# A change to a kernel

A Trainium2 kernel in raw Bass. Each change is traced through the code before it is run; then its result is given, and at the end why.

## The inputs

From the reference program:

~~~python
kernel_name = 'mk_adaln_attn_ffn_d1_seqx_r4_ed4c62'
~~~

The reference program's inputs, by name, type and shape:

~~~text
x: float32 [128, 64, 1024]
itok_B_0_15: int32 [128]
L0_cond_weights: float32 [16, 64, 64]
L0_attn_Wqkv: float32 [1024, 768]
L0_attn_bqkv: float32 [768]
L0_attn_Wo: float32 [256, 1024]
L0_attn_bo: float32 [1024]
L0_cond2_weight: float32 [16, 1024, 1024]
L0_ffn_W: float32 [1024, 1024]
L0_ffn_b: float32 [1024]
L0_ffn_A: float32 [64, 1024]
L0_ffn_B: float32 [1024, 64]
L0_ffn_gate_w: float32 [4, 1024]
L0_ffn_gate_b: float32 [4]
~~~

## The kernel

This version passes the check below. Parts that the changes do not touch are left out, as marked.

~~~python
from contextlib import ExitStack
import concourse.bass as bass
from concourse import mybir
F32, F16, I32 = mybir.dt.float32, mybir.dt.float16, mybir.dt.int32
ALU = mybir.AluOpType
ACT = mybir.ActivationFunctionType
AX = mybir.AxisListType
P = 128
S = 64
T = 1024
K = T // P
DH = 256
NC = 16
R = 64
RANKS = (8, 16, 32, 64)
G4 = len(RANKS)
RG = R + G4
BT = K * S
PT2 = 2 * BT
GR = 2 * PT2
RING = 4
PART = 2
STAGE = 2
UNIT = PART * T
TS = 4
PIECES = ((0, T), (T, T + T // 2), (T + T // 2, 2 * T))
NPC = len(PIECES)
SX = 16.0
SZ = 4.0
SC = 16.0
SW = 256.0
SP = 256.0
SU = 32.0
SO = SZ * SU
SQ = SZ * SC
EXP_SCALE = 1.0 / (SQ * SQ * DH ** 0.5)
MASKED = -1.0e30
B_QK, B_V, B_O, B_F, NBIAS = 0, 4, 6, 14, 22
def wait(eng, sem, i, a, b):
    if isinstance(i, int):
        if a * i + b > 0:
            eng.wait_ge(sem, a * i + b)
    else:
        assert a + b > 0, "the first looped step would wait for nothing: peel it"
        eng.wait_ge(sem, a * i + b)
def build(nc, NB, x_in, ids_in, wc_in, wqkv_in, wo_in, w2_in, w_in, ag_in, bl_in, bias_in, gb_in, out, x1, ws):
    NP = NB // 2
    GA = NP // 2
    IA = GA // 2
    NSL, GB, IB = NP, GA, IA
    assert GA % RING == 0 and NB <= P
    HALF, NLOAD = NB // 2, NC + 1
    UNITS_A, UNITS = NC * TS, NC * TS + K // PART
    assert UNITS_A == NP
    FA = 8 * GA
    ctx = ExitStack()
    with ctx:
        def sb(name, shape, dt):
            return ctx.enter_context(nc.sbuf_tensor(name, shape, dt))
        def sem(name):
            return ctx.enter_context(nc.semaphore(name))
# ... lines 62 to 70 left out
        NQ = 3 * DH
# ... lines 72 to 129 left out
        def carve(rows_, n):
            taken[0] += n
            assert taken[0] <= 2 * K * P
            return scratch[0:rows_, taken[0] - n:taken[0]]
# ... lines 134 to 152 left out
        E_, CNT, ONE, UPTO, USED = (per_c[:, n:n + 1] for n in range(5))
        START = [per_c[:, 5 + n:6 + n] for n in range(2)]
        VALID = [per_c[:, 7 + n:8 + n] for n in range(2)]
        KEY = [per_c[:, 9 + n:10 + n] for n in range(2)]
        AT = [per_c[:, 11 + n:12 + n] for n in range(2)]
        late = sb("late", [1, 2], F32)
        order = sb("order", [1, NB + NSL + 3 * NLOAD + 2], I32)
        SRC, NEED, COND, STREAM, AFTER = 0, NB, NB + NSL, NB + NSL + NLOAD, NB + NSL + 2 * NLOAD
        BEGIN = AFTER + NLOAD
        S_OWN, S_SLOT, S_COUNT, S_KEYS, S_SEGMENTS = 3, 10, 11, 23, 31
        bank = [ctx.enter_context(nc.psum_tensor(f"bank{n}", [P, 512], F32)) for n in range(8)]
# ... lines 164 to 210 left out
        NCH = len(chunks)
        s_chunk = [sem(f"chunk{n}_loaded") for n in range(NCH)]
        def unit_halves(q, final):
            if final is not None:
                return [wf[:, h * K * T + final * UNIT:h * K * T + (final + 1) * UNIT] for h in range(2)]
            return [split_w[:, q % 2, h, :] for h in range(2)]
        def group_cols(g, lo=0, n=GR):
            return xr[:, bass.ds((g % RING) * GR + lo, n)]
        def batch_view(i, q, b):
            v = group_cols(2 * i + q // 2, (q % 2) * PT2 + b * BT, BT)
            return v.rearrange("p (k s) -> p k s", k=K)
        def split_view(q, b, half):
            return xs[:, q % 2, :, half * P + b * S:half * P + (b + 1) * S]
        def chunk_view(g, m):
            return group_cols(g).rearrange("p (b k s) -> p b k s", b=4, k=K)[:, :, m, :]
        def group_before(i, u):
            if u == 1:
                return i, 0
            return None if isinstance(i, int) and i == 0 else (i - 1, 1)
        def out_share(q, n, last):
            if last and q >= 2:
                return [] if q == 2 else [2 * n, 2 * n + 1]
            return [4 * (q % 2) + n]
        def x_ready(eng, i, q, phase_b):
            u = (q // 2) % 2
            n = q // 4
            if phase_b:
                wait(eng, s_x[u], i, 64, 16 * IA + 64 * (n + 1))
            elif isinstance(i, int) and i == 0 and q == 0:
                eng.wait_ge(s_x_first, 16)
            else:
                wait(eng, s_x[u], i, 16, 16 * (n + 1))
        block = ctx.enter_context(nc.Block())
        @block.sync
        def _(sp):
            def load_x(i, u):
                sp.dma_start(group_cols(2 * i + u), x_in[bass.ds(2 * i + u, 1), :, :].rearrange("a p n -> (a p) n")
                             ).then_inc(s_x[u], 16)
            def load_mix(i, q):
                n = q % 4
                wait(sp, s_wcl, i, 4, q - 3)
                sp.sem_inc(s_turn_sp, 1)
                for b in range(2):
                    e = sp.value_load(idr_i[0:1, bass.ds(8 * i + 2 * q + b, 1)], min_val=0, max_val=NC - 1)
                    dst = wcf[b * S:(b + 1) * S, n, :].rearrange("p (t d) -> p t d", t=2)[:, :, b * S:(b + 1) * S]
                    src = wc_in[bass.ds(e, 1), :, :, :].rearrange("a c t d -> (a c) t d")
                    sp.dma_start(dst, src).then_inc(s_wc[n], 16)
            def load_chunk(n):
                src, dst, _, _ = chunks[n]
                sp.dma_start(dst, src).then_inc(s_chunk[n], 16)
            def store_x1(i, u):
                wait(sp, s_res, i, 16, 8 * (u + 1))
                sp.sem_inc(s_turn_sp, 1)
                sp.dma_start(x1[bass.ds(4 * (2 * i + u), 4), :, :].rearrange("b p n -> p b n"),
                             group_cols(2 * i + u).rearrange("p (b n) -> p b n", b=4)).then_inc(s_st[u], 16)
            def load_unit(i, q):
                if isinstance(i, int) and 4 * i + q >= UNITS_A:
                    n = 4 * i + q - UNITS_A
                    src = w_in[:, n * UNIT:(n + 1) * UNIT]
                else:
                    src = w2_in[bass.ds(i, 1), :, q * UNIT:(q + 1) * UNIT].rearrange("a p n -> (a p) n")
                sp.dma_start(stage[:, q % 2, :], src).then_inc(s_unit[q % 2], 16)
            def store_unit(i, q):
                dst = ws[bass.ds(i, 1), :, q, :, :].rearrange("a p h n -> (a p) h n")
                sp.dma_start(dst, split_w[:, q % 2, :, :]).then_inc(s_us[q % 2], 16)
            def unit_turn(i, q):
                wait(sp, s_wul, i, 4 * NPC, NPC * (q - 1))
                sp.sem_inc(s_turn_sp, 1)
                if q < 2:
                    store_unit(i - 1, q + 2)
                else:
                    store_unit(i, q - 2)
                load_unit(i, q)
            def batches(i, u):
                return [sp.value_load(order[0:1, bass.ds(SRC + 4 * (2 * i + u) + b, 1)], min_val=0, max_val=NB - 1)
                        for b in range(4)]
# ... lines 287 to 310 left out
            def body(i, first=False, last=False):
                for u in range(2):
# ... lines 313 to 318 left out
                    for j in range(2):
                        q = 2 * u + j
                        if not (last and q >= 2):
                            load_mix(i, q + 2)
                    here = (i, 2) if u == 0 else (i + 1, 0)
                    unit_turn(*here)
                    if u == 1:
# ... lines 326 to 338 left out
            def load_slots(i, u, rs):
                for b, r in enumerate(rs):
                    sp.dma_start(group_cols(2 * i + u, b * BT, BT),
                                 x1[bass.ds(r, 1), :, :].rearrange("a p n -> (a p) n")).then_inc(s_x[u], 16)
            def store_out(i, u):
                rs = batches(i, u)
                wait(sp, s_res, i, 16, FA + 8 * (u + 1))
                sp.sem_inc(s_turn_sp, 1)
                for b, r in enumerate(rs):
                    sp.dma_start(out[bass.ds(r, 1), :, :].rearrange("a p n -> (a p) n"),
                                 group_cols(2 * i + u, b * BT, BT)).then_inc(s_out[u], 16)
# ... lines 350 to 431 left out
        def _(act):
            Copy, Iden = ACT.Copy, ACT.Identity
            def x_hi(i, q, phase_b=False):
                x_ready(act, i, q, phase_b)
                for b in range(2):
                    last = nc.scalar.activation(split_view(q, b, 0), batch_view(i, q, b), Copy, scale=SX)
                last.then_inc(s_xh, 1)
            def mix_hi(i, q):
                wait(act, s_wc[q % 4], i, 32, 32 * (q // 4 + 1))
                wait(act, s_u, i, 4, q - 1)
                nc.scalar.activation(wch[:, q % 2, :], wcf[:, q % 4, :], Copy, scale=SC).then_inc(s_wch, 1)
            def chunk_hi(n):
                _, src, hi, _ = chunks[n]
                act.wait_ge(s_chunk[n], 16)
                nc.scalar.activation(hi, src, Copy, scale=SW).then_inc(s_wh, 1)
# ... lines 447 to 455 left out
            def unit_hi(i, q, pieces, final=None):
                for c in pieces:
                    if c == 0:
                        wait(act, s_unit[q % 2], i, 32, 16 * (q // 2) + 16)
                        if final is None:
                            wait(act, s_us[q % 2], i, 32, 16 * (q // 2))
                    lo, hi = PIECES[c]
                    nc.scalar.activation(unit_halves(q, final)[0][:, lo:hi], stage[:, q % 2, lo:hi], Copy,
                                         scale=SW).then_inc(s_wuh, 1)
            def out_chunks(i, u, ms, phase_b=False):
                n0 = FA if phase_b else 0
                b0 = B_F if phase_b else B_O
                for m in ms:
                    x_ready(act, i, 2 * u + 1, phase_b)
                    split = (NP if phase_b else 0) + 2 * u + 2
                    wait(act, s_xl, i, 4, split)
                    ring = chunk_view(2 * i + u, m)
                    nc.scalar.activation(ring, ring, Iden, bias=bias[:, b0 + m:b0 + m + 1]).then_inc(s_ft, 1)
            def z_hi(i, q):
                wait(act, s_z, i, 4, q + 1)
                for h in range(2):
                    e = nc.scalar.activation(zh[:, q % 2, h * 384:(h + 1) * 384], zps[q % 2][h][:, 0:384], Copy,
                                             scale=SZ / (SX * SW))
                e.then_inc(s_zh, 1)
            def a_step(i, q, last=False):
                u, j = q // 2, q % 2
                before = group_before(i, u)
                def oo(n):
                    if before:
                        out_chunks(*before, out_share(q, n, last))
                unit_hi(i, q, (0, 1))
                wait(act, s_qk, i, 4, q + 1)
                for c in range(4):
                    e = nc.scalar.activation(qkh[:, c, :], qkps[:, c * P:(c + 1) * P], Iden, bias=biasq[:, c:c + 1])
                e.then_inc(s_qkh, 1)
                if not (last and q == 3):
                    mix_hi(i, q + 1)
                unit_hi(i, q, (2,))
                oo(0)
                wait(act, s_sm, i, 4, q + 1)
                nc.scalar.activation(ex[:, :], sm[:, :], ACT.Exp, bias=soft[:, 0:1], scale=-1.0,
                                     accum_out=soft[:, 1:2]).then_inc(s_e, 1)
                if not (last and q >= 2):
                    x_hi(i, q + 2)
                oo(1)
                wait(act, s_t, i, 4, q + 1)
                nc.scalar.copy(pth[:, :], chps[:, 0:P]).then_inc(s_pth, 1)
                oo(2)
                wait(act, s_u, i, 4, q + 1)
                nc.scalar.activation(uh[:, :], chps[:, 0:P], Copy, scale=SU / (SC * SP)).then_inc(s_uh, 1)
                if not (last and q == 3):
                    z_hi(i, q + 1)
                oo(3)
                wait(act, s_o, i, 4, q + 1)
                for c in range(2):
                    e = nc.scalar.activation(oh[:, u, c, j * P:(j + 1) * P], chps[:, c * P:(c + 1) * P], Iden,
                                             bias=biasq[:, 4 + c:5 + c])
                e.then_inc(s_oh, 1)
            def a_body(i, last=False):
                for q in range(4):
                    a_step(i, q, last)
            act.wait_ge(s_bias, 16)
            nc.scalar.activation(biasq[:, 0:4], bias[:, B_QK:B_QK + 4], Copy, scale=SQ).then_inc(s_bq, 1)
            nc.scalar.activation(biasq[:, 4:6], bias[:, B_V:B_V + 2], Copy, scale=SO).then_inc(s_bq, 1)
            act.wait_ge(s_bq, 2)
            z_hi(0, 0)
            for q in range(4):
                a_step(0, q)
                if q == 1:
                    chunk_hi(K + 2)
                    chunk_hi(K + 3)
            with act.Fori(1, IA - 1) as i:
                a_body(i)
            a_body(IA - 1, last=True)
            last_g = group_cols(GA - 1).rearrange("p (b n) -> p b n", b=4)
            def store_half(h):
                act.wait_ge(s_res, FA - 4 + 4 * h)
                n = slice(h * BT // 2, (h + 1) * BT // 2)
                act.dma_start(x1[NB - 4:NB, :, n].rearrange("b p n -> p b n"), last_g[:, :, n]).then_inc(s_last, 16)
            act.sem_inc(s_last, 1)
            out_chunks(IA - 1, 1, range(6))
            store_half(0)
            out_chunks(IA - 1, 1, range(6, K))
            store_half(1)
            def y_set(i, q, t):
                wait(act, s_c2, i, 16, 4 * q + t + 1 + TS)
                wait(act, s_yf, i, 16, 4 * q + t - 1)
                src = c2ps[t][:, :].rearrange("p (m h n) -> p m h n", m=2, h=2)
                nc.scalar.activation(tt[:, t % 2, :, :], src[:, :, 1, :], Copy, scale=1.0 / SW).then_inc(s_tt, 1)
                wait(act, s_yf, i, 16, 4 * q + t + 1)
                nc.scalar.copy(yh[:, q // 2, 2 * t:2 * t + 2, (q % 2) * P:(q % 2 + 1) * P], yf[:, t % 2, :, :]
                               ).then_inc(s_yh, 1)
            def gate_copy(i, q):
                wait(act, s_g, i, 4, q + 1)
                wait(act, s_gs, i, 4, q)
                nc.scalar.copy(gt[:, :], gps[:, RG:2 * RG]).then_inc(s_gt, 1)
            def gate_exp(i, u):
                wait(act, s_dd, i, 2, u + 1)
                nc.scalar.activation(ee[:, :, :], dd[:, :, :], ACT.Exp).then_inc(s_ee, 1)
            def middle_copy(i, u):
                wait(act, s_mt, i, 2, u + 1)
                nc.scalar.copy(mT[:, :], mtps).then_inc(s_mT, 1)
            def b_step(i, q, first=False, last=False):
                u, j = q // 2, q % 2
                pi, pu = (i, 0) if u == 1 else (i - 1, 1)
                y_set(i, q, 0)
                if q > 0:
                    gate_copy(i, q - 1)
                elif not first:
                    gate_copy(i - 1, 3)
                before = not (first and u == 0)
                if j == 0 and before:
                    gate_exp(pi, pu)
                if first and q < 2:
                    if q == 0:
                        for n in range(2):
                            act.wait_ge(s_us[n], 16 + 16 * UNITS_A // 2)
                    unit_hi(IA, 2 * q, range(NPC), 2 * q)
                y_set(i, q, 1)
                if first and q < 2:
                    unit_hi(IA, 2 * q + 1, range(NPC), 2 * q + 1)
                if not (last and q == 3):
                    x_hi(i, q + 1, phase_b=True)
                y_set(i, q, 2)
                y_set(i, q, 3)
                if j == 0 and before:
                    middle_copy(pi, pu)
                if before:
                    out_chunks(pi, pu, range(4 * j, 4 * j + 4), phase_b=True)
            def b_body(i, first=False, last=False):
                for q in range(4):
                    b_step(i, q, first, last)
            x_hi(0, 0, phase_b=True)
            b_body(0, first=True)
            with act.Fori(1, IB - 1) as i:
                b_body(i)
            b_body(IB - 1, last=True)
            gate_copy(IB - 1, 3)
            gate_exp(IB - 1, 1)
            middle_copy(IB - 1, 1)
            out_chunks(IB - 1, 1, range(K), phase_b=True)
        @block.vector
        def _(dve):
            v = nc.vector
            v.memset(wcf[:, :, :], 0.0).then_inc(s_zero, 1)
            for a in range(2):
                for b in range(2):
                    v.memset(mask[a * S:(a + 1) * S, b * S:(b + 1) * S], 0.0 if a == b else MASKED).then_inc(s_zero, 1)
            done = [0]
            def link(ins):
                done[0] += 1
                ins.then_inc(s_sort, 1)
                dve.wait_ge(s_sort, done[0])
            dve.wait_ge(s_ids, 32)
            dve.wait_ge(s_cst, 9)
            dve.wait_ge(s_zero, 5)
            link(v.tensor_copy(cols[0:NB, 2:3], idc_i[0:NB, :]))
            link(v.tensor_copy(idr[0:NB, :], idr_i[0:NB, :]))
            link(v.tensor_scalar(own[0:NB, :], iota_e[0:NB, :], cols[0:NB, 2:3], None, ALU.is_equal))
            link(v.tensor_scalar(same[0:NB, :], idr[0:NB, :], cols[0:NB, 2:3], None, ALU.is_equal))
            link(v.tensor_tensor(same[0:NB, :], same[0:NB, :], lower[0:NB, :], ALU.mult))
            link(v.tensor_scalar(idr[0:NB, :], idr[0:NB, :], cols[0:NB, 2:3], None, ALU.is_lt))
            link(v.tensor_tensor_reduce(out=idr[0:NB, :], in0=idr[0:NB, :], in1=same[0:NB, :], scale=1.0, scalar=0.0,
                                        op0=ALU.add, op1=ALU.add, accum_out=place[0:NB, :]))
            link(v.tensor_scalar(cols[0:NB, 1:2], place[0:NB, :], float(HALF), -float(NB - 1), ALU.is_ge, ALU.mult))
            link(v.scalar_tensor_tensor(out=place[0:NB, :], in0=place[0:NB, :], scalar=2.0, in1=cols[0:NB, 1:2],
                                        op0=ALU.mult, op1=ALU.add))
            link(v.tensor_scalar(hot[0:NB, :], iota_s[0:NB, :], place[0:NB, :], None, ALU.is_equal))
            assert done[0] == S_SLOT
            def count_conditions():
                dve.wait_ge(s_sp, 1)
                link(v.tensor_copy(CNT, trps[0:NC, 0:1]))
                assert done[0] == S_COUNT
            def find_segments():
                dve.wait_ge(s_sp, 2)
                link(v.tensor_copy(UPTO, trps[0:NC, 0:1]))
                link(v.tensor_tensor(START[0], UPTO, CNT, ALU.subtract))
                link(v.tensor_scalar(USED, CNT, 1.0, None, ALU.min))
                link(v.tensor_scalar(START[1], START[0], float(HALF), 0.0, ALU.subtract, ALU.max))
                link(v.tensor_scalar(VALID[0], START[0], float(HALF), USED, ALU.is_lt, ALU.mult))
                link(v.tensor_scalar(VALID[1], UPTO, float(HALF), USED, ALU.is_gt, ALU.mult))
                big = float(4 * NB)
                for u in range(2):
                    link(v.tensor_scalar(KEY[u], START[u], 2.0, big + u, ALU.mult, ALU.add))
                    link(v.scalar_tensor_tensor(out=KEY[u], in0=VALID[u], scalar=-big, in1=KEY[u], op0=ALU.mult,
                                                op1=ALU.add))
                    link(v.tensor_scalar(diag[:, u * NC:(u + 1) * NC], ident[0:NC, 0:NC], KEY[u], None, ALU.mult))
                assert done[0] == S_KEYS
            def order_segments():
                dve.wait_ge(s_sp, 3)
                for u in range(2):
                    link(v.tensor_scalar(less[:, :], trps[0:NC, 0:2 * NC], KEY[u], None, ALU.is_lt))
                    link(v.reduce_sum(AT[u], less[:, :], axis=AX.X))
                    link(v.tensor_scalar(load_hot[u], iota_s[0:NC, 0:NLOAD], AT[u], VALID[u], ALU.is_equal, ALU.mult))
                    link(v.tensor_scalar(begun[u], iota_s[0:NC, 0:NSL], START[u], VALID[u], ALU.is_ge, ALU.mult))
                assert done[0] == S_SEGMENTS
            def take_rows():
                dve.wait_ge(s_sp, 4)
                link(v.tensor_copy(rows[:, :], trps[0:1, 0:NB + 4 * NLOAD + NSL]))
            def write_order():
                n = NB + 4 * NLOAD
                link(v.tensor_copy(order[0:1, SRC:SRC + NB], rows[:, 0:NB]))
                link(v.tensor_copy(order[0:1, NEED:NEED + NSL], rows[:, n:n + NSL]))
                conds, streams, starts, valid = (rows[:, NB + r * NLOAD:NB + (r + 1) * NLOAD] for r in range(4))
                link(v.tensor_copy(order[0:1, COND:COND + NLOAD], conds))
                link(v.tensor_copy(order[0:1, STREAM:STREAM + NLOAD], streams))
                link(v.scalar_tensor_tensor(out=starts, in0=valid, scalar=-float(NSL), in1=starts, op0=ALU.mult,
                                            op1=ALU.add))
                link(v.tensor_scalar(order[0:1, AFTER:AFTER + NLOAD], starts, float(NSL), None, ALU.add))
                link(v.tensor_tensor(late[:, :], rows[:, 0:2], rows[:, 2:4], ALU.max))
                link(v.tensor_tensor(late[:, 0:1], late[:, 0:1], late[:, 1:2], ALU.max))
                for n, (each, least) in enumerate(((16, 16 * (IA - 1)), (32, 1))):
                    link(v.tensor_scalar(late[:, 1:2], late[:, 0:1], float(NB - 8), float(each), ALU.is_ge, ALU.mult))
                    last = v.tensor_scalar(order[0:1, BEGIN + n:BEGIN + n + 1], late[:, 1:2], float(least), None, ALU.add)
                    if n == 0:
                        link(last)
                last.then_inc(s_order, 1)
            def unit_lo(i, q, pieces, final=None):
                for c in pieces:
                    wait(dve, s_wuh, i, 4 * NPC, NPC * q + c + 1)
                    lo, hi = PIECES[c]
                    high, low = unit_halves(q, final)
                    v.scalar_tensor_tensor(out=low[:, lo:hi], in0=stage[:, q % 2, lo:hi], scalar=SW,
                                           in1=high[:, lo:hi], op0=ALU.mult, op1=ALU.subtract).then_inc(s_wul, 1)
            def x_lo(i, q, b, phase_b=False):
                x_ready(dve, i, q, phase_b)
                wait(dve, s_xh, i, 4, (NP if phase_b else 0) + q + 1)
                e = v.scalar_tensor_tensor(out=split_view(q, b, 1), in0=batch_view(i, q, b), scalar=SX,
                                           in1=split_view(q, b, 0), op0=ALU.mult, op1=ALU.subtract)
                if b == 1:
                    e.then_inc(s_xl, 1)
            def mix_lo(i, q):
                wait(dve, s_wch, i, 4, q + 1)
                v.scalar_tensor_tensor(out=wcl[:, q % 2, :], in0=wcf[:, q % 4, :], scalar=SC, in1=wch[:, q % 2, :],
                                       op0=ALU.mult, op1=ALU.subtract).then_inc(s_wcl, 1)
            def chunk_lo(n):
                _, src, hi, lo = chunks[n]
                dve.wait_ge(s_wh, n + 1)
                v.scalar_tensor_tensor(out=lo, in0=src, scalar=SW, in1=hi, op0=ALU.mult,
                                       op1=ALU.subtract).then_inc(s_wl, 1)
# ... lines 696 to 707 left out
            for n in (K, K + 1):
                chunk_lo(n)
            def residual(i, u, ms, phase_b=False):
                n0 = FA if phase_b else 0
                for m in ms:
                    wait(dve, s_ft, i, 16, n0 + 8 * u + m + 1)
                    wait(dve, s_f, i, 16, n0 + 8 * u + m + 1)
                    ring = chunk_view(2 * i + u, m)
                    if phase_b:
                        cross = fps[m % 2][:, 2 * P:4 * P].rearrange("p (b s) -> p b s", b=4)
                        v.scalar_tensor_tensor(out=ring, in0=cross, scalar=1.0 / (SX * SW), in1=ring,
                                               op0=ALU.mult, op1=ALU.add).then_inc(s_fs, 1)
                        wait(dve, s_fs, i, 16, 8 * u + m + 1)
                    src, scale = (fps, 1.0 / (SX * SW)) if phase_b else (wops, 1.0 / (SO * SW))
                    v.scalar_tensor_tensor(out=ring, in0=src[m % 2][:, 0:2 * P].rearrange("p (b s) -> p b s", b=4),
                                           scalar=scale, in1=ring, op0=ALU.mult, op1=ALU.add).then_inc(s_res, 1)
            def z_lo(i, q):
                wait(dve, s_zh, i, 4, q + 1)
                for h in range(2):
                    c = slice(h * 384, (h + 1) * 384)
                    e = v.scalar_tensor_tensor(out=zl[:, q % 2, c], in0=zps[q % 2][h][:, 0:384],
                                               scalar=SZ / (SX * SW), in1=zh[:, q % 2, c], op0=ALU.mult,
                                               op1=ALU.subtract)
                e.then_inc(s_zl, 1)
            def a_step(i, q, last=False):
                u, j = q // 2, q % 2
                before = group_before(i, u)
                def oo(n):
                    if before:
                        residual(*before, out_share(q, n, last))
                unit_lo(i, q, (0, 1))
                wait(dve, s_qkh, i, 4, q + 1)
# ... lines 740 to 767 left out
                                       op0=ALU.mult, op1=ALU.subtract).then_inc(s_ul, 1)
                if not (last and q == 3):
                    z_lo(i, q + 1)
                oo(3)
                wait(dve, s_oh, i, 4, q + 1)
                for c in range(2):
                    e = v.scalar_tensor_tensor(out=ol[:, u, c, j * P:(j + 1) * P], in0=chps[:, c * P:(c + 1) * P],
                                               scalar=biasq[:, 4 + c:5 + c], in1=oh[:, u, c, j * P:(j + 1) * P],
                                               op0=ALU.add, op1=ALU.subtract)
                e.then_inc(s_ol, 1)
            def a_body(i, last=False):
                for q in range(4):
                    a_step(i, q, last)
            z_lo(0, 0)
            for q in range(4):
                a_step(0, q)
                if q == 1:
                    chunk_lo(K + 2)
                    chunk_lo(K + 3)
                if q == 2:
                    write_order()
            with dve.Fori(1, IA - 1) as i:
                a_body(i)
            a_body(IA - 1, last=True)
            residual(IA - 1, 1, range(K))
            dve.wait_ge(s_gb, 32)
            def y_set(i, q, t):
                wait(dve, s_yl, i, 16, 4 * q + t - 1)
                wait(dve, s_tt, i, 16, 4 * q + t + 1)
                src = c2ps[t][:, :].rearrange("p (m h n) -> p m h n", m=2, h=2)
                v.scalar_tensor_tensor(out=yf[:, t % 2, :, :], in0=src[:, :, 0, :], scalar=1.0 / SW, in1=tt[:, t % 2, :, :],
                                       op0=ALU.mult, op1=ALU.add).then_inc(s_yf, 1)
                wait(dve, s_yh, i, 16, 4 * q + t + 1)
                c = slice((q % 2) * P, (q % 2 + 1) * P)
                v.tensor_tensor(yl[:, q // 2, 2 * t:2 * t + 2, c], yf[:, t % 2, :, :], yh[:, q // 2, 2 * t:2 * t + 2, c],
                                ALU.subtract).then_inc(s_yl, 1)
            def gate_sum(i, q):
                wait(dve, s_gt, i, 4, q + 1)
                v.tensor_tensor(gs[:, q % 2, :], gps[:, 0:RG], gt[:, :], ALU.add).then_inc(s_gs, 1)
            STEPS = 12
            def gating(i, u, part):
                n = [0 if part == 1 else 5]
                def link(ins):
                    n[0] += 1
                    ins.then_inc(s_chain, 1)
                    wait(dve, s_chain, i, 2 * STEPS, u * STEPS + n[0])
                if part == 1:
                    wait(dve, s_gs, i, 4, 2 * u + 2)
                    link(v.scalar_tensor_tensor(out=sc[:, :, :], in0=gs[:, :, R:RG], scalar=1.0 / (SX * SW),
                                                in1=gb[:, :, :], op0=ALU.mult, op1=ALU.add))
                    pairs = sc[:, :, :].rearrange("p h (a b) -> p h a b", b=2)
                    link(v.tensor_tensor(pm[:, :, :], pairs[:, :, :, 0], pairs[:, :, :, 1], ALU.max))
                    link(v.tensor_tensor(m012[:, :, :], pm[:, :, 0:1], sc[:, :, 2:3], ALU.max))
                    link(v.tensor_tensor(m123[:, :, :], pm[:, :, 1:2], sc[:, :, 1:2], ALU.max))
                    link(v.tensor_tensor(mx[:, :, :], pm[:, :, 0:1], pm[:, :, 1:2], ALU.max))
                    v.tensor_tensor(dd[:, :, :], sc[:, :, :], mx[:, :, :].to_broadcast([P, 2, G4]),
                                    ALU.subtract).then_inc(s_dd, 1)
                    return
                wait(dve, s_ee, i, 2, u + 1)
                link(v.reduce_sum(den[:, :], ee[:, :, :], axis=AX.X))
                link(v.reciprocal(ptop[:, :], den[:, :]))
                link(v.reciprocal(itop[:, :], ptop[:, :]))
                w = cw[:, :, 0:1]
                link(v.tensor_tensor(w, ptop[:, :].rearrange("p (h a) -> p h a", a=1),
                                     itop[:, :].rearrange("p (h a) -> p h a", a=1), ALU.mult))
                v.tensor_tensor(cw[:, :, 1:2], m123[:, :, :], sc[:, :, 0:1], ALU.is_gt)
                v.tensor_tensor(cw[:, :, 2:3], pm[:, :, 1:2], pm[:, :, 0:1], ALU.is_gt)
                link(v.tensor_tensor(cw[:, :, 3:4], sc[:, :, 3:4], m012[:, :, :], ALU.is_gt))
                lo = 0
                for r, hi in enumerate(RANKS):
                    n_c = hi - lo
                    f = cw[:, :, r:r + 1].to_broadcast([P, 2, n_c])
                    e = v.scalar_tensor_tensor(out=mf[:, :, lo:hi], in0=gs[:, :, lo:hi], scalar=1.0 / SW, in1=f,
                                               op0=ALU.mult, op1=ALU.mult)
                    lo = hi
                link(e)
                v.tensor_tensor(mf[:, :, RANKS[0]:R], mf[:, :, RANKS[0]:R],
                                w.to_broadcast([P, 2, R - RANKS[0]]), ALU.mult).then_inc(s_chain, 1)
                wait(dve, s_chain, i, 2 * STEPS, (u + 1) * STEPS)
                v.tensor_copy(mhl[:, :, 0:R], mf[:, :, :]).then_inc(s_m, 1)
                wait(dve, s_m, i, 4, 2 * u + 1)
                v.tensor_tensor(mhl[:, :, R:2 * R], mf[:, :, :], mhl[:, :, 0:R], ALU.subtract).then_inc(s_m, 1)
            def b_step(i, q, first=False, last=False):
                u, j = q // 2, q % 2
                pi, pu = (i, 0) if u == 1 else (i - 1, 1)
                before = not (first and u == 0)
                y_set(i, q, 0)
                if q > 0:
                    gate_sum(i, q - 1)
                elif not first:
                    gate_sum(i - 1, 3)
                if j == 0 and before:
                    gating(pi, pu, 1)
                if first and q < 2:
                    unit_lo(IA, 2 * q, range(NPC), 2 * q)
                y_set(i, q, 1)
                if first and q < 2:
                    unit_lo(IA, 2 * q + 1, range(NPC), 2 * q + 1)
                if j == 0 and before:
                    gating(pi, pu, 2)
                if not (last and q == 3):
                    for b in range(2):
                        x_lo(i, q + 1, b, phase_b=True)
                y_set(i, q, 2)
                y_set(i, q, 3)
                if before:
                    residual(pi, pu, range(4 * j, 4 * j + 4), phase_b=True)
            def b_body(i, first=False, last=False):
                for q in range(4):
                    b_step(i, q, first, last)
            for b in range(2):
                x_lo(0, 0, b, phase_b=True)
            b_body(0, first=True)
            with dve.Fori(1, IB - 1) as i:
                b_body(i)
            b_body(IB - 1, last=True)
            gate_sum(IB - 1, 3)
            gating(IB - 1, 1, 1)
            gating(IB - 1, 1, 2)
            residual(IB - 1, 1, range(K), phase_b=True)
        @block.tensor
        def _(pe):
            mm = nc.tensor.matmul
            def three(dst, pairs):
                n = len(pairs)
                for k, (ah, al, bh, bl) in enumerate(pairs):
                    mm(dst, ah, bh, start=(k == 0), stop=False)
                    mm(dst, ah, bl, start=False, stop=False)
                    e = mm(dst, al, bh, start=False, stop=(k == n - 1))
                return e
            def sort_counts():
                pe.wait_ge(s_cst, 9)
                pe.wait_ge(s_sort, S_OWN)
                mm(trps[0:NC, 0:1], own[0:NB, :], ones[0:NB, 0:1], start=True, stop=True).then_inc(s_sp, 1)
            def sort_upto():
                pe.wait_ge(s_sort, S_COUNT)
                mm(trps[0:NC, 0:1], tri[:, NC:2 * NC], CNT, start=True, stop=True).then_inc(s_sp, 1)
            def sort_keys():
                pe.wait_ge(s_sort, S_KEYS)
                mm(trps[0:NC, 0:2 * NC], ones[0:NC, 0:NC], diag[:, :], start=True, stop=True).then_inc(s_sp, 1)
            def sort_rows():
                pe.wait_ge(s_sort, S_SEGMENTS)
                mm(trps[0:1, 0:NB], cols[0:NB, 0:1], hot[0:NB, :], start=True, stop=True)
                for r, by in enumerate(((E_, E_), (None, ONE), START, (ONE, ONE))):
                    dst = trps[0:1, NB + r * NLOAD:NB + (r + 1) * NLOAD]
                    for u in range(2):
                        if by[u] is not None:
                            mm(dst, by[u], load_hot[u], start=(u == 0 or by[0] is None), stop=(u == 1))
                dst = trps[0:1, NB + 4 * NLOAD:NB + 4 * NLOAD + NSL]
                for u in range(2):
                    last = mm(dst, ONE, begun[u], start=(u == 0), stop=(u == 1))
                last.then_inc(s_sp, 1)
            def z_part(i, q, ks, start_up=False):
                if ks[0] == 0:
                    wait(pe, s_xl, i, 4, q + 1)
                    wait(pe, s_zl, i, 4, q - 1)
                for k in ks:
                    if start_up:
                        pe.wait_ge(s_wl, k + 1)
                    a, b = xs[:, q % 2, k, 0:P], xs[:, q % 2, k, P:2 * P]
                    for lhs, rhs in ((a, wq_h), (a, wq_l), (b, wq_h)):
                        for h in range(2):
                            e = mm(zps[q % 2][h][:, 0:384], lhs, rhs[:, k, h * 384:(h + 1) * 384],
                                   start=(k == 0 and lhs is a and rhs is wq_h),
                                   stop=(k == K - 1 and lhs is b))
                if ks[-1] == K - 1:
                    e.then_inc(s_z, 1)
            def out_products(i, u, ms):
                wait(pe, s_ol, i, 4, 2 * u + 2)
                for m in ms:
                    wait(pe, s_res, i, 16, 8 * u + m - 1)
                    c = slice(m * P, (m + 1) * P)
                    three(wops[m % 2][:, 0:2 * P],
                          [(wo_h[:, d, c], wo_l[:, d, c], oh[:, u, d, :], ol[:, u, d, :]) for d in range(2)]
                          ).then_inc(s_f, 1)
            def a_step(i, q, last=False):
                u, j = q // 2, q % 2
                more = not (last and q == 3)
                zz = (lambda *ks: z_part(i, q + 1, ks)) if more else (lambda *ks: None)
                r = q % 2
                before = group_before(i, u)
                def oo(n):
                    if before:
                        out_products(*before, out_share(q, n, last))
                zz(0, 1)
                wait(pe, s_zl, i, 4, q + 1)
                wait(pe, s_wcl, i, 4, q + 1)
                for c in range(4):
                    d = slice(c * P, (c + 1) * P)
                    e = three(qkps[:, d], [(zh[:, r, d], zl[:, r, d], wch[:, r, 0:P], wcl[:, r, 0:P])])
                e.then_inc(s_qk, 1)
                zz(2, 3)
                oo(0)
                wait(pe, s_qkl, i, 4, q + 1)
                wait(pe, s_ol, i, 4, q)
                three(chps[:, 0:P], [(qkh[:, c, :], qkl[:, c, :], qkh[:, 2 + c, :], qkl[:, 2 + c, :])
                                     for c in range(2)]).then_inc(s_s, 1)
                zz(4, 5)
                oo(1)
                wait(pe, s_p, i, 4, q + 1)
                nc.tensor.transpose(chps[:, 0:P], pn[:, :], ident[:, :]).then_inc(s_t, 1)
                zz(6)
                oo(2)
                wait(pe, s_ptl, i, 4, q + 1)
                three(chps[:, 0:P], [(wch[:, r, P:2 * P], wcl[:, r, P:2 * P], pth[:, :], ptl[:, :])]).then_inc(s_u, 1)
                zz(7)
                oo(3)
                wait(pe, s_ul, i, 4, q + 1)
                for c in range(2):
                    d = slice(2 * DH + c * P, 2 * DH + (c + 1) * P)
                    e = three(chps[:, c * P:(c + 1) * P], [(zh[:, r, d], zl[:, r, d], uh[:, :], ul[:, :])])
                e.then_inc(s_o, 1)
            def a_body(i, last=False):
                for q in range(4):
                    a_step(i, q, last)
            sort_counts()
            z_part(0, 0, [0], start_up=True)
            sort_upto()
            z_part(0, 0, [1], start_up=True)
            sort_keys()
            z_part(0, 0, [2], start_up=True)
            sort_rows()
            z_part(0, 0, range(3, K), start_up=True)
            a_step(0, 0)
            a_step(0, 1)
            pe.wait_ge(s_wl, K + 2)
            pe.wait_ge(s_sort, S_SEGMENTS + 1)
            a_step(0, 2)
            a_step(0, 3)
            with pe.Fori(1, IA - 1) as i:
                a_body(i)
            a_body(IA - 1, last=True)
            out_products(IA - 1, 1, range(K))
            def cond_set(i, q, t, need):
                pe.wait_ge(s_pt[t], 16 * need)
                wait(pe, s_yf, i, 16, 4 * q + t - 3)
                x_pair = xs[:, q % 2, :, :]
                for m in range(2):
                    y_m = c2ps[t][:, m * 2 * P:(m + 1) * 2 * P]
                    for b in range(2):
                        hi, lo = (w2v[:, b, t, h, :].rearrange("p (k n) -> p k n", k=K) for h in range(2))
                        c = slice(m * P, (m + 1) * P)
                        at = slice(b * S, (b + 1) * S)
                        both = y_m.rearrange("p (l n) -> p l n", l=2)[:, :, at]
                        for k in range(K):
                            x_k = x_pair[:, k, :].rearrange("p (l n) -> p l n", l=2)[:, :, at]
                            mm(both, hi[:, k, c], x_k, start=(k == 0), stop=False)
                        for k in range(K):
                            e = mm(y_m[:, at], lo[:, k, c], x_pair[:, k, at], start=False, stop=(k == K - 1))
                e.then_inc(s_c2, 1)
            def gate(i, q):
                u, c = q // 2, slice((q % 2) * P, (q % 2 + 1) * P)
                wait(pe, s_yl, i, 16, 4 * q + 4)
                wait(pe, s_gs, i, 4, q)
                for k in range(K):
                    mm(gps[:, 0:2 * RG], yh[:, u, k, c], ag[:, k, :], start=(k == 0), stop=False)
                for k in range(K):
                    e = mm(gps[:, 0:RG], yl[:, u, k, c], ag[:, k, 0:RG], start=False, stop=(k == K - 1))
                e.then_inc(s_g, 1)
            def transposes(i, u):
                wait(pe, s_m, i, 4, 2 * u + 2)
                for h in range(2):
                    e = nc.tensor.transpose(mtps[:, h * P:(h + 1) * P], mhl[:, h, :], ident16[:, :])
                e.then_inc(s_mt, 1)
            def ffn_main(i, u, m):
                if isinstance(i, int) and i == 0 and u == 0 and m == 0:
                    pe.wait_ge(s_wul, NPC * UNITS)
                wait(pe, s_res, i, 16, FA + 8 * u + m - 1)
                c = slice(m * P, (m + 1) * P)
                for k in range(K):
                    mm(fps[m % 2][:, :], wf_h[:, k, c], yhl[:, u, k, :], start=(k == 0), stop=False)
                for k in range(K):
                    mm(fps[m % 2][:, 0:2 * P], wf_l[:, k, c], yh[:, u, k, :], start=False, stop=False)
            def ffn_lora(i, u, m):
                wait(pe, s_mT, i, 2, u + 1)
                c = slice(m * P, (m + 1) * P)
                dst = fps[m % 2][:, 0:2 * P]
                mm(dst, bl_h[:, c], mT[:, :], start=False, stop=False)
                mm(dst, bl_l[0:R, c], mT[0:R, :], start=False, stop=True).then_inc(s_f, 1)
            def ffn(i, u, ms):
                for m in ms:
                    ffn_main(i, u, m)
                    ffn_lora(i, u, m)
            def b_step(i, q, first=False):
                u, j = q // 2, q % 2
                pi, pu = (i, 0) if u == 1 else (i - 1, 1)
                before = not (first and u == 0)
                need = pe.value_load(order[0:1, bass.ds(NEED + 4 * i + q, 1)], min_val=1, max_val=NLOAD)
                wait(pe, s_xl, i, 4, NP + q + 1)
                cond_set(i, q, 0, need)
                if q > 0:
                    gate(i, q - 1)
                elif not first:
                    gate(i - 1, 3)
                for t in range(1, TS):
                    cond_set(i, q, t, need)
                if j == 0 and before:
                    transposes(pi, pu)
                if before:
                    ffn(pi, pu, range(4 * j, 4 * j + 4))
            def b_body(i, first=False):
                for q in range(4):
                    b_step(i, q, first)
            pe.wait_ge(s_order, 1)
            pe.wait_ge(s_wl, NCH)
            pe.wait_ge(s_res, FA)
            pe.sem_inc(s_c2, TS)
            for i in range(IB):
                b_body(i, first=(i == 0))
            gate(IB - 1, 3)
            for m in range(2):
                ffn_main(IB - 1, 1, m)
            transposes(IB - 1, 1)
            for m in range(2):
                ffn_lora(IB - 1, 1, m)
            ffn(IB - 1, 1, range(2, K))
def kernel(x, itok_B_0_15, L0_cond_weights, L0_attn_Wqkv, L0_attn_bqkv, L0_attn_Wo, L0_attn_bo, L0_cond2_weight,
           L0_ffn_W, L0_ffn_b, L0_ffn_A, L0_ffn_B, L0_ffn_gate_w, L0_ffn_gate_b):
    import numpy as np
    from concourse import bacc
    from concourse.bass_utils import run_bass_kernel_spmd
    a = {n: np.asarray(v) for n, v in locals().items() if n not in ("np", "bacc", "run_bass_kernel_spmd")}
    x = a["x"]
    NB = x.shape[0]
    def chunked(w):
        return np.ascontiguousarray(w.reshape(-1, P, w.shape[1]).transpose(1, 0, 2).reshape(P, -1))
    wc = a["L0_cond_weights"]
    bias = np.concatenate([a[n].reshape(-1, P).T for n in ("L0_attn_bqkv", "L0_attn_bo", "L0_ffn_b")], axis=1)
    bt = a["L0_ffn_B"].T
    arrays = {
        "x_in": x.reshape(NB // 4, 4, S, K, P).transpose(0, 4, 1, 3, 2).reshape(NB // 4, P, GR),
        "ids_in": a["itok_B_0_15"].reshape(1, NB),
        "wc_in": np.stack([wc, wc.transpose(0, 2, 1)], axis=2),
        "wqkv_in": chunked(a["L0_attn_Wqkv"]),
        "wo_in": chunked(a["L0_attn_Wo"]),
        "w2_in": a["L0_cond2_weight"].transpose(0, 2, 1).reshape(NC, K, P, TS, T // TS).transpose(0, 2, 3, 1, 4).reshape(NC, P, K * T),
        "w_in": chunked(a["L0_ffn_W"].T),
        "ag_in": chunked(np.concatenate([a["L0_ffn_A"], a["L0_ffn_gate_w"]], axis=0).T),
        "bl_in": np.concatenate([bt, bt], axis=0),
        "bias_in": bias,
        "gb_in": a["L0_ffn_gate_b"].reshape(1, G4),
    }
    arrays = {n: np.ascontiguousarray(v) for n, v in arrays.items()}
    nc = bacc.Bacc("TRN2", target_bir_lowering=False, num_devices=1)
    args = {n: nc.dram_tensor(n, v.shape, mybir.dt.from_np(v.dtype), kind="ExternalInput").ap()
            for n, v in arrays.items()}
    out = nc.dram_tensor("out", [NB, P, BT], F32, kind="ExternalOutput").ap()
    x1 = nc.dram_tensor("x1", [NB, P, BT], F32, kind="Internal").ap()
    ws = nc.dram_tensor("ws", [NC, P, TS, 2, K * T // TS], mybir.dt.float16, kind="Internal").ap()
    build(nc, NB, out=out, x1=x1, ws=ws, **args)
    r = run_bass_kernel_spmd(nc, [arrays], core_ids=[0])
    got = np.asarray(r.results[0]["out"])
    return np.ascontiguousarray(got.reshape(NB, P, K, S).transpose(0, 3, 2, 1)).reshape(NB, S, T)
~~~

## The check

Each version is built for the chip and then run in the instruction-level simulator with its race detector on. The run must end, and the outputs must be finite and agree with the reference within bounds. A version can fail by a data race, a semaphore race, a deadlock, NaN or inf, wrong values, a read of memory that it has not written, or a refusal by the build. The simulator fills memory that was never written with NaN and refuses most reads of bytes that still belong to an earlier tile.

## Change 1, to the kernel above

~~~diff
--- before.py
+++ after.py
@@ -566,6 +566,8 @@
                 before = not (first and u == 0)
                 if j == 0 and before:
                     gate_exp(pi, pu)
+                if before:
+                    out_chunks(pi, pu, range(4 * j, 4 * j + 4), phase_b=True)
                 if first and q < 2:
                     if q == 0:
                         for n in range(2):
@@ -577,11 +579,9 @@
                 if not (last and q == 3):
                     x_hi(i, q + 1, phase_b=True)
                 y_set(i, q, 2)
-                y_set(i, q, 3)
                 if j == 0 and before:
                     middle_copy(pi, pu)
-                if before:
-                    out_chunks(pi, pu, range(4 * j, 4 * j + 4), phase_b=True)
+                y_set(i, q, 3)
             def b_body(i, first=False, last=False):
                 for q in range(4):
                     b_step(i, q, first, last)
@@ -860,6 +860,8 @@
                     gating(pi, pu, 1)
                 if first and q < 2:
                     unit_lo(IA, 2 * q, range(NPC), 2 * q)
+                if before and j == 1:
+                    residual(pi, pu, [4], phase_b=True)
                 y_set(i, q, 1)
                 if first and q < 2:
                     unit_lo(IA, 2 * q + 1, range(NPC), 2 * q + 1)
@@ -868,10 +870,14 @@
                 if not (last and q == 3):
                     for b in range(2):
                         x_lo(i, q + 1, b, phase_b=True)
+                if before and j == 1:
+                    residual(pi, pu, [5], phase_b=True)
                 y_set(i, q, 2)
+                if before:
+                    residual(pi, pu, [0, 1] if j == 0 else [6], phase_b=True)
                 y_set(i, q, 3)
                 if before:
-                    residual(pi, pu, range(4 * j, 4 * j + 4), phase_b=True)
+                    residual(pi, pu, [2, 3] if j == 0 else [7], phase_b=True)
             def b_body(i, first=False, last=False):
                 for q in range(4):
                     b_step(i, q, first, last)
@@ -1060,11 +1066,14 @@
                 elif not first:
                     gate(i - 1, 3)
                 for t in range(1, TS):
+                    if before and j == 1:
+                        ffn(pi, pu, [3 + t])
                     cond_set(i, q, t, need)
-                if j == 0 and before:
-                    transposes(pi, pu)
+                    if before and j == 0 and t == 2:
+                        transposes(pi, pu)
+                        ffn(pi, pu, [0, 1])
                 if before:
-                    ffn(pi, pu, range(4 * j, 4 * j + 4))
+                    ffn(pi, pu, [2, 3] if j == 0 else [7])
             def b_body(i, first=False):
                 for q in range(4):
                     b_step(i, q, first)
~~~

### Trace

**1. The diff, hunk by hunk.**
- ACT `b_step`: `out_chunks(...phase_b=True)` moves from the end of the step to just after `gate_exp`. It touches ring chunks and `s_ft`.
- ACT: `middle_copy` moves ahead of `y_set(i, q, 3)`. It touches `mtps`, `mT`, `s_mt`, `s_mT`.
- DVE: residual [4] goes before `y_set` 1 when j=1.
- DVE: residual [5] goes before `y_set` 2 (j=1). [0, 1] or [6] goes before `y_set` 3. [2, 3] or [7] goes last. These touch the ring, `fps`, `s_fs`, `s_res`.
- PE: for j=0, `transposes` and `ffn` [0, 1] follow `cond_set` 2, and [2, 3] follow `cond_set` 3. For j=1, `ffn` 4, 5, 6 precede `cond_set` 1, 2, 3, and 7 comes last.

**2. Can the earlier bias add overwrite x before it is split?** `out_chunks` writes the ring in place after `wait(act, s_xl, i, 4, split)` with split = NP+2u+2.
- Step (0,2), group (0,0): needs NP+2. DVE ran `x_lo(0,0)` before the loop, `x_lo(0,1)` in step 0 and `x_lo(0,2)` in step 1, so NP+3 is coming regardless of ACT's present step.
- Step (i,0), group (i-1,1): needs 4(i-1)+NP+4. The last of these is `x_lo(i-1,3)`, in step (i-1,2).

Each `x_lo` first waits on `s_xh`, so ACT's own reads are covered too. The same `s_xl` wait both protects the data and is reachable. `x_ready` there concerns a group already consumed.

**3. ffn inputs.** Does `ffn` 0 now run before its `yh`/`yl` exist? In step (i,2), `gate(i,1)` follows `cond_set` 0 and waits `s_yl` at 16i+4·1+4, which is every `y_set` through step 1. In step (i,0) `gate(i-1,3)` does the same. Both precede the ffn in PE order. `yh` is complete because each `yl` instruction waits on `s_yh`.

The first ffn keeps `pe.wait_ge(s_wul, NPC * UNITS)`. Its last `unit_lo` pieces are in DVE step 1, ahead of step 2.

**4. Overwriting `yh`.** Slot u=0 is rewritten at step (i+1,0). ACT's `y_set` there waits for that step's `s_c2`, and PE issues `ffn` 7 of step (i,3) before that `cond_set`. The Trainium skill states that matmuls start and complete in program order, so `s_c2` implies the ffn reads ended. DVE writes `yl` only after the matching `s_yh`.

The `xs` slot for q+1 was read by the cond sets of q-1. `x_hi` still follows `y_set` 1, whose `s_c2` wait orders it.

**5. `fps` reuse.** `ffn_main` waits `s_res` at 16i+FA+8u+m-1. Relative to a group's start:
- m=0 needs -1: the previous group's residual 6, bank `fps[0]`.
- m=1 needs 0: residual 7.
- m=2 needs 1 and m=3 needs 2: residuals 0 and 1, placed before DVE `y_set` 3.
- m=4 needs 3, m=5 needs 4: residuals 2 and 3, at the end of the j=0 step.
- m=6 needs 5: residual 4, after `y_set` 0.
- m=7 needs 6: residual 5, before `y_set` 2.

`s_res` is incremented by the second residual instruction, after both halves of `fps` are read; the first is waited on through `s_fs`. PE therefore never enters the bank DVE is reading. Cond sets between ffns use other tensors, `c2ps`, and each ffn group finishes in `ffn_lora` before another instruction group begins.

**6. Deadlock walk, j=0.** PE: cond 0, gate, cond 1, cond 2, transposes, ffn 0, 1, cond 3, ffn 2, 3.
- Transposes wait `s_m`, from DVE `gating` part 2, after DVE `y_set` 1. That part needs `s_ee`, which ACT gives before its `y_set` 1.
- `ffn_lora` 0 waits `s_mT`. ACT reaches `middle_copy` after `y_set` 2, which needs cond 2 (already issued) and DVE's `yf` for t=2.
- DVE reaches `y_set` 2 after `x_lo(i,q+1)`, whose `x_hi` precedes ACT's `y_set` 2. For j=0 that x belongs to the group already loaded.
- DVE residuals 0 and 1 then wait `s_f` 1 and 2 from PE, and `s_ft` 1 and 2 from the early `out_chunks`.

Does ffn 0 or 1 need cond 3? No, and neither needs a residual of its own group. Cond 3 then runs, ACT and DVE do `y_set` 3, and ffn 2, 3 find residuals 0, 1 done. Had `middle_copy` stayed after `y_set` 3, PE would have waited on `mT` while ACT waited on cond 3; the moved line removes that cycle.

**7. Deadlock walk, j=1.** PE: cond 0, gate, ffn 4, cond 1, ffn 5, cond 2, ffn 6, cond 3, ffn 7. DVE: `y_set` 0, `gate_sum`, residual 4, `y_set` 1, `x_lo`, residual 5, `y_set` 2, residual 6, `y_set` 3, residual 7.

Residual 4 needs ffn 4 (before cond 1) and `s_ft` 5, which ACT issues before its `y_set` 1. Residual 5 needs ffn 5, before cond 2. Residual 6 needs ffn 6, before cond 3. Ffn 6 needs residual 4, which stands before `x_lo`, so cond 3 does not hang on the next group's load. Ffn 7 needs residual 5, whose wait for that load existed for `y_set` 2 already. Every edge points backward.

**8. `mT` and `mtps`.** Does `middle_copy` overwrite `mT` under an older `ffn_lora`? It waits `s_mt`, whose transposes follow the old group's ffn 7 in PE order. Transposes cannot overwrite `mtps` early either: the previous group's lora had waited `s_mT`.

Where does `mtps` live? Its bank line is left out. A `c2ps` or `fps` bank is contradicted by printed lines. Cond sets fill all 512 columns of each `c2ps` bank, and the former order wrote `mtps` without waiting for their evacuation. The epilogue runs `ffn_main` 0, 1 before `transposes` and continues accumulating. If it shared with `gps`, `s_m` follows `gate_sum`, and the next gate follows a lora that waited on `s_mT`, so that also holds.

**9. `mhl`, loop edges and SP.** The next `gating` writes `mhl` after the residuals of the former group, whose `s_f` waits imply its transposes ended. Step (0,0) and (0,1) have `before` false, so nothing is emitted. Steps (0,2), (0,3) use group (0,0). In the looped engines `i - 1` enters the same wait forms, with a+b positive. The tail still expects all eight residuals of (IB-1,0), and residual 7 ends step 3.

`s_ft`, `s_f` and `s_res` keep one incrementing engine and ascending m. The bodies of `body_b` and `load_condition` are left out; the shown `store_out` waits on a full eight residuals, still finished at the end of the j=1 step. No new operand or shape appears.

**10. Weighing.** No fault was found. The riskiest new dependence is ffn 0 and 1 ahead of cond 3, closed by `middle_copy` standing before `y_set(i, q, 3)`; the riskiest access is the early in-place bias add, closed by `wait(act, s_xl, i, 4, split)`. Remaining doubt lies in the unseen SP lines. The forecast is a pass.

Verdict before the run: it passes the check (chance of passing: 90 in 100).

### Result

The version passed the check. It also gave the right result on a Trainium2 chip.

## Why change 1 passed

A near version deadlocked:

~~~text
DeadlockException: Deadlock detected!
simulate(): machine quiescent with 41 timeline(s) still parked — deadlock:
  core 0 I-1908: parked on SemWait { wait: SyncWait { sync_type: semaphore, id: 165, ant_name: Some("y_set_done"), wait_mode: sem_ge_reg, wait_value: None, wait_reg: Some("Pool_tmp_1905") }, receive_overhead_ns: 8 }
  core 0 I-4223: parked on SemWait { wait: SyncWait { sync_type: semaphore, id: 167, ant_name: Some("y_summed"), wait_mode: sem_ge_imm, wait_value: Some(14), wait_reg: None }, receive_overhead_ns: 8 }
[cut]
~~~

From that version to this one:

~~~diff
--- before.py
+++ after.py
@@ -567,4 +567,6 @@
                 if j == 0 and before:
                     gate_exp(pi, pu)
+                if before:
+                    out_chunks(pi, pu, range(4 * j, 4 * j + 4), phase_b=True)
                 if first and q < 2:
                     if q == 0:
@@ -575,6 +577,4 @@
                 if first and q < 2:
                     unit_hi(IA, 2 * q + 1, range(NPC), 2 * q + 1)
-                if before:
-                    out_chunks(pi, pu, range(4 * j, 4 * j + 4), phase_b=True)
                 if not (last and q == 3):
                     x_hi(i, q + 1, phase_b=True)
~~~

The easiest place to break was j=1. The Vector engine now runs `residual(pi, pu, [4], phase_b=True)` before `y_set(i, q, 1)`, and that residual waits on `s_ft`. Only the Scalar engine's `out_chunks` raises `s_ft`. Here `out_chunks` stands before the Scalar engine's own `y_set` 1, so the residual can finish and `yf` for t=1 can follow.

The near version put `out_chunks` after that `y_set`. There the Scalar engine waits in `wait(act, s_yf, i, 16, 4 * q + t + 1)` for a sum that the Vector engine issues only after residual 4. Residual 4 in turn waits for the `s_ft` that comes after that wait. The first step with `before` true and j=1 is i=0, q=3, where the wait is 12+1+1=14. The message shows I-4223 parked on "y_summed" at 14. That "y_summed" is `s_yf` is likely, since its declaration is not printed. The t=3 form `4 * q + t - 1` also gives 14, but the Scalar engine reaches it only after passing 14 at t=1. I-1908, on "y_set_done", is likely downstream.

The deciding rule comes from the code: an engine issues its waits in order, so a producer placed behind a wait cannot feed what that wait needs.

The trace in hindsight. The forecast was right. Step 7 decided it: residual 4 needs `s_ft` 5, "which ACT issues before its `y_set` 1". This is exactly the order whose loss deadlocked the near version. Step 5 is false where it says "each ffn group finishes in `ffn_lora` before another instruction group begins": the tail runs `ffn_main` for m=0 and m=1, then `transposes`, then `ffn_lora`. Step 8 says so itself, and the change does not touch that tail. Its other recounted numbers hold. Step 8 is false where it says that the former order wrote `mtps` without waiting for the evacuation of the `c2ps` banks: `transposes` waits on `s_m`, which follows the Vector engine's `y_set` 1, so `c2ps[0]` and `c2ps[1]` had been read by then. The claim holds only for `c2ps[2]` and `c2ps[3]`. Step 8's bank of `mtps` therefore rested on left-out lines and an "if", and step 9 left `body_b` and `load_condition` open. The pass in the simulator and the right result on the chip settle both doubts for this run. Step 6's cycle with a late `middle_copy` is not run.

To carry over. When consumers on one engine are moved between handshakes with a second engine, check for each that its producer on the second engine stands before the handshake that waits for what the first engine issues after that consumer.
